# A change to a kernel

A Trainium2 kernel in raw Bass. Each change is traced through the code before it is run; then its result is given, and at the end why.

## The inputs

From the reference program:

~~~python
kernel_name = 'mk_seq_preln_d1_jaxref_r4_f90dc3'
~~~

The reference program's inputs, by name, type and shape:

~~~text
L0_attn_x: float32 [4, 1024, 256]
L0_attn_time_maa_k: float32 [1, 1, 256]
L0_attn_time_maa_v: float32 [1, 1, 256]
L0_attn_time_maa_r: float32 [1, 1, 256]
L0_attn_time_maa_g: float32 [1, 1, 256]
L0_attn_time_decay: float32 [16, 1]
L0_attn_time_faaaa: float32 [16, 1]
L0_attn_Wr: float32 [256, 256]
L0_attn_Wk: float32 [256, 256]
L0_attn_Wv: float32 [256, 256]
L0_attn_Wg: float32 [256, 256]
L0_attn_Wo: float32 [256, 256]
L0_attn_ln_w: float32 [256]
L0_attn_ln_b: float32 [256]
L0_ffn_gate_w: float32 [8, 256]
L0_ffn_w1: float32 [8, 256, 896]
L0_ffn_w2: float32 [8, 896, 256]
L0_ffn_w3: float32 [8, 256, 896]
~~~

## The kernel

This version passes the check below. Parts that the changes do not touch are left out, as marked.

~~~python
from contextlib import ExitStack
import numpy as np
import concourse.bass as bass
from concourse import mybir
F32 = mybir.dt.float32
F32R = mybir.dt.float32r
I32 = mybir.dt.int32
U32 = mybir.dt.uint32
ALU = mybir.AluOpType
ACT = mybir.ActivationFunctionType
AX_X = mybir.AxisListType.X
P = 128
# ... lines 13 to 18 left out
TPS = 2
W = TPS * Q
# ... lines 21 to 42 left out
ROWS = 3
# ... lines 44 to 80 left out
    def wait(self, eng, sem, per=1, more=0):
        v = self.count(per, more)
        if self.reg is None:
            if v > 0:
                eng.wait_ge(sem, v)
        else:
            assert per * (self.least + self.const) + more > 0
            eng.wait_ge(sem, v)
            if eng in At.alone:
                eng.sem_inc(At.alone[eng], 1)
    def valid(self, n):
        return self.reg is not None or 0 <= self.const < n
class Chain:
# ... lines 94 to 103 left out
    def reset(self):
        if self.n:
            self.sync()
            self.eng.sem_inc(self.sem, -self.n)
            self.n = 0
# ... lines 109 to 158 left out
class Kept:
    def __init__(self, nc, sb):
# ... lines 161 to 163 left out
        self.gated = [sb(f"gated{k}", [P, CW]) for k in range(2)]
# ... lines 165 to 196 left out
def phase_a(nc, sb, ps, ctx, sem, ident, x, maa, decay_row, decay_ch, u_row, weights, lnw, lnb, gateT, disp, out,
# ... lines 198 to 246 left out
    gT = [sb(f"gT{k}", [P, KT, W]) for k in range(2)]
# ... lines 248 to 256 left out
    zg = sb("zg", [P, KT, W])
# ... lines 258 to 276 left out
    before = [sb(f"before{r}", [P, TPS + 1, E]) for r in range(2)]
# ... lines 278 to 285 left out
    pS = ps("pS", [P, BANDS, KT, 2, Q])
# ... lines 287 to 305 left out
    rT_ready, kT_ready, v_ready, gT_ready = sem("rT_ready"), sem("kT_ready"), sem("v_ready"), sem("gT_ready")
# ... lines 307 to 313 left out
    z_ready, zg_ready, wo_done = sem("z_ready"), sem("zg_ready"), sem("wo_done")
# ... lines 315 to 320 left out
    count_done, slot_ready, sent = sem("count_done"), sem("slot_ready"), [sem(f"sent{k}") for k in range(ROWS)]
    dve_chain, pool_chain = sem("dve_chain"), sem("pool_chain")
# ... lines 323 to 336 left out
    def wait(eng, s, n):
        if n > 0:
            eng.wait_ge(s, n)
# ... lines 340 to 347 left out
    def on_sync(sp):
# ... lines 349 to 360 left out
        sp.dma_start(zg[:], weights[5].rearrange("(k p) c -> p k c", p=P)).then_inc(wo_in, 16)
# ... lines 362 to 389 left out
    def on_gpsimd(pool):
        chain = Chain(pool, pool_chain)
# ... lines 392 to 397 left out
        chain.add(nc.gpsimd.affine_select(out=cut_off[:], in_=cut_off[:], compare_op=ALU.is_gt, fill=FAR,
                                          base=0, pattern=[[1, Q]], channel_multiplier=-1))
# ... lines 400 to 402 left out
        def tables():
# ... lines 404 to 416 left out
            chain.reset()
            nc.gpsimd.engine_nop().then_inc(set_pool, 1)
        def empty_rows():
            chain.link(nc.gpsimd.memset(empty, 0.0))
            chain.link(nc.gpsimd.tensor_copy(empty[:, :, ROW - 1].bitcast(I32), empty_i[:]))
            chain.reset()
            nc.gpsimd.engine_nop().then_inc(set_pool, 1)
        def norm(b, ready, mv, nmean, var, rstd, shift, used, out_ready):
            pool.wait_ge(ready, b + 1)
            pool.wait_ge(set_pool, 1)
            chain.add(nc.gpsimd.tensor_scalar(nmean[:], mv[:, :, 0], -1.0, None, ALU.mult))
# ... lines 428 to 430 left out
            nc.gpsimd.tensor_tensor(shift[:], nmean[:], rstd[:], ALU.mult).then_inc(out_ready, 1)
        def norm1(b):
            if 0 <= b < STEPS:
                wait(pool, std_ready, b)
                norm(b, stat1_ready, mv1, nmean1, var1, rstd1, shift1, xn_ready, rstd1_ready)
                nc.gpsimd.tensor_tensor(std_all[:, b, :], var1[:], rstd1[:], ALU.mult).then_inc(std_ready, 1)
        def norm2(b):
            if 0 <= b < STEPS:
                wait(pool, lexp_ready, b)
                norm(b, stat2_ready, mv2, nmean2, var2, rstd2, shift2, xn2_ready, rstd2_ready)
                pool.wait_ge(lmax_ready, b + 1)
                nc.gpsimd.tensor_tensor(nbias[:], nlmax[:], rstd2[:], ALU.mult).then_inc(bias_ready, 1)
        def decayed_r(b):
            if 0 <= b < STEPS:
# ... lines 445 to 448 left out
                nc.gpsimd.tensor_tensor(
                    r_dec[:].rearrange("p k (t i) -> p k t i", i=Q), rT[:].rearrange("p k (t i) -> p k t i", i=Q),
                    rdecay[:].unsqueeze(2).to_broadcast([P, KT, TPS, Q]), ALU.mult).then_inc(rdec_ready, 1)
        def mixed_g(b):
            if 0 <= b < STEPS:
# ... lines 454 to 457 left out
                for k in range(KT):
                    chain.add(nc.gpsimd.tensor_scalar(mixed[3][:, k, :], diff[:, k, :], maa_sb[:, 3, k:k + 1], None, ALU.mult))
# ... lines 460 to 462 left out
            if 0 <= i < NPIECE:
                m, q = i // WP, i % WP
                pool.wait_ge(whi_ready, i + 1)
                nc.gpsimd.tensor_tensor(split.piece(1, m, q), raw_piece(wraw[m % 2], m, q), split.piece(0, m, q).bitcast(F32),
                                        ALU.subtract).then_inc(wlo_ready, 1)
        def scatter(b, tiles=range(TPS)):
            if 0 <= b < STEPS:
                r = b % ROWS
                if tiles[0] == 0:
                    if b == 0:
                        pool.wait_ge(empty_out, 16 * 2 * E)
                    wait(pool, sent[r], SENT * (b // ROWS))
                    pool.wait_ge(xn2_ready, b + 1)
                    chain.add(nc.gpsimd.tensor_copy(row[r][:, :, ROW - 1].bitcast(I32), tok[:, TPS * b:TPS * (b + 1)]))
                    pool.wait_ge(slot_ready, b + 1)
                    chain.sync()
                for t in tiles:
                    for k in range(2):
                        nc.gpsimd.indirect_dma_start(
                            disp, bass.IndirectOffsetOnAxis(ap=slot_i[r][:, t, k:k + 1], axis=0),
                            row[r][:, t, :], None,
                            bounds_check=E * SLOTS - 1, oob_is_err=False).then_inc(sent[r], 16)
        def gated(b):
            if 0 <= b < STEPS:
                pool.wait_ge(z_ready, b + 1)
                pool.wait_ge(gT_ready, b + 1)
                wait(pool, wo_done, b)
                if b == 0:
                    pool.wait_ge(fold_done, 1)
                nc.gpsimd.tensor_tensor(zg[:], z[:], gT[b % 2][:], ALU.mult).then_inc(zg_ready, 1)
        def early_index():
            pool.wait_ge(rows_in, 16)
            nc.gpsimd.tensor_copy(kept.index[:, EARLY_T], kept.xtok[:, EARLY_T, ROW - 1].bitcast(I32)).then_inc(index_early, 1)
        for c in range(-3, TAIL):
            norm2(c - 2)
            mixed_g(c + 1)
            gated(c - 1)
            if c < TAIL - 1:
                scatter(c - 4, range(0, 1))
            decayed_r(c + 1)
            if c == -1:
                empty_rows()
            if c < TAIL - 1:
                scatter(c - 4, range(1, TPS))
            weight_low(c - 6)
            if c >= TAIL - 2:
                scatter(c - 3)
            norm1(c + 3)
            if c == -3:
                tables()
            chain.reset()
        norm2(13)
# ... lines 515 to 530 stand in the diff
    def on_scalar(act):
        for dst, src in ((lam_row, decay_row), (lam_ch, decay_ch)):
            nc.scalar.dma_start(dst[:], src).then_inc(decay_in, 16)
        act.wait_ge(decay_in, 32)
        nc.scalar.activation(lam_row[:], lam_row[:], ACT.Exp)
        nc.scalar.activation(lam_ch[:], lam_ch[:], ACT.Exp).then_inc(set_act, 1)
        def mask_table():
            act.wait_ge(set_dve, 1)
            nc.scalar.activation(dmask[:], dmask[:], ACT.Exp).then_inc(set_act, 1)
        def decay_tables():
            for k in range(KT):
                nc.scalar.activation(rdecay[:, k, :], colf[:], ACT.Exp, scale=lam_ch[:, k:k + 1])
            nc.scalar.activation(kdecay[:], lam_row[:], ACT.Exp, scale=rest[:, 0:1])
            nc.scalar.activation(sdecay[:], lam_ch[:], ACT.Exp, scale=-float(Q)).then_inc(set_act, 1)
        def normed2(b):
            if 0 <= b < STEPS:
                act.wait_ge(rstd2_ready, b + 1)
                wait(act, sent[b % ROWS], SENT * (b // ROWS))
                for t in range(TPS):
                    ins = nc.scalar.activation(row[b % ROWS][:, t, 0:C], x1[b % 2][:, t, :], ACT.Identity,
                                               scale=rstd2[:, t:t + 1], bias=shift2[:, t:t + 1])
                ins.then_inc(xn2_ready, 1)
        def receptance(b):
            if 0 <= b < STEPS:
                act.wait_ge(proj_done[0], b + 1)
                wait(act, rdec_ready, b)
                nc.scalar.copy(rT[:], pA[:]).then_inc(rT_ready, 1)
        def pairs(b):
            if 0 <= b < STEPS:
                act.wait_ge(proj_done[0], b + 1)
                if b == 0:
                    act.wait_ge(set_dve, 2)
                wait(act, att_done, TPS * b)
                for e in range(2):
                    ins = nc.scalar.activation(r_pair[:, :, e, :], pA[:], ACT.Copy, scale=parity[:, e:e + 1])
                ins.then_inc(pair_ready, 1)
        def key(b):
            if 0 <= b < STEPS:
                act.wait_ge(proj_done[1], b + 1)
                wait(act, att_done, TPS * b)
                wait(act, kt_done, b)
                nc.scalar.copy(kT[:], pB[:]).then_inc(kT_ready, 1)
        def folded():
            act.wait_ge(fold_done, 1)
            act.wait_ge(late_in, 16 * NLATE)
            nc.scalar.copy(WO[:, :, C:C + E], p_fold).then_inc(fold_ready, 1)
        def keep_logits(b):
            if 0 <= b < STEPS:
                act.wait_ge(logit_done, b + 1)
                wait(act, sum_ready, b - 1)
                nc.scalar.copy(xg[b % 2][:], p_logit).then_inc(xg_ready, 1)
        def keep_y(b):
# ... lines 583 to 593 left out
        def logit_exp(b):
            if 0 <= b < STEPS:
                act.wait_ge(bias_ready, b + 1)
                act.wait_ge(sum_ready, b + 1)
                wait(act, took_ready, b)
                for t in range(TPS):
                    ins = nc.scalar.activation(lexp[:, t, :], logit[:, t, :], ACT.Exp, scale=rstd2[:, t:t + 1], bias=nbias[:, t:t + 1])
                ins.then_inc(lexp_ready, 1)
# ... lines 602 to 648 left out
        def gate(b):
            if 0 <= b < STEPS:
                act.wait_ge(proj_done[3], b + 1)
                wait(act, zg_ready, b - 1)
                nc.scalar.activation(gT[b % 2][:], pB[:], ACT.Gelu).then_inc(gT_ready, 1)
        def scaled(b):
            if 0 <= b < STEPS:
# ... lines 656 to 658 left out
                wait(act, zg_ready, b)
# ... lines 660 to 662 left out
                ins.then_inc(z_ready, 1)
# ... lines 664 to 666 left out
        def early_gate(f):
            act.wait_ge(h_done, f + 1)
            wait(act, hid_ready, f - 1)
            nc.scalar.activation(kept.gated[f % 2][:], early_p1[f % 2], ACT.Silu).then_inc(gated_ready, 1)
        def early_hidden_hi(f):
            act.wait_ge(hid_ready, f + 1)
            nc.scalar.copy(kept.hh[:, f, :], kept.hid[f % 2][:]).then_inc(hh_ready, 1)
        for c in range(-2, TAIL):
            group_log(c - 1)
            value(c)
            if c == 0:
                folded()
            turned1(c + 1)
            group_rstd(c - 1)
            logit_exp(c - 2)
            gate(c)
            normed1(c + 2)
            scaled(c - 1)
            normed2(c - 2)
            receptance(c + 1)
            pairs(c + 1)
            if c == -1:
                mask_table()
            key(c + 1)
            if c == -1:
                decay_tables()
            square_y(c)
            weight_high(c - 4)
            keep_y(c)
            column(c + 1)
            keep_logits(c + 1)
        group_log(14)
        value(15)
        group_rstd(14)
        scaled(14)
        logit_exp(13)
        normed2(13)
        gate(15)
        square_y(15)
        keep_y(15)
        early_hi(0)
        early_hi(1)
        group_log(15)
        group_rstd(15)
        scaled(15)
        logit_exp(14)
        early_gate(0)
        early_gate(1)
        early_hidden_hi(0)
        normed2(14)
        early_hidden_hi(1)
# ... lines 718 to 726 stand in the diff
        early_gate(5)
        early_hidden_hi(5)
        early_gate(6)
        early_hidden_hi(6)
    def on_vector(dve):
        chain = Chain(dve, dve_chain)
        dve.wait_ge(set_pool, 1)
        chain.link(nc.vector.tensor_copy(lag[:], lag_i[:]))
        chain.add(nc.vector.scalar_tensor_tensor(lag[:], lag[:], 0.0, cut_off[:], ALU.min, ALU.add))
        chain.add(nc.vector.tensor_copy(colf[:], col_i[:]))
        chain.add(nc.vector.tensor_copy(rest[:], rest_i[:]))
        chain.add(nc.vector.memset(state[0][:], 0.0))
        chain.reset()
        def decay_logs():
            dve.wait_ge(set_act, 1)
            for lam in (lam_ch, lam_row):
                chain.add(nc.vector.tensor_scalar(lam[:], lam[:], LAM_MAX, LAM_MIN, ALU.min, ALU.max))
            chain.sync()
            nc.vector.tensor_tensor(dmask[:], lam_row[:].unsqueeze(2).to_broadcast([P, H, Q]),
                                    lag[:].unsqueeze(1).to_broadcast([P, H, Q]), ALU.mult).then_inc(set_dve, 1)
        def center_v():
            dve.wait_ge(proj_in[2], 16)
            wv4 = WV.rearrange("p k (h n) -> p (k h) n", n=N)
            chain.link(nc.vector.reduce_sum(vmean[:], wv4, axis=AX_X))
            chain.link(nc.vector.tensor_scalar(vmean[:], vmean[:], 1.0 / N, None, ALU.mult))
            nc.vector.tensor_tensor(wv4, wv4, vmean[:].unsqueeze(2).to_broadcast([P, KT * H, N]), ALU.subtract).then_inc(set_dve, 1)
        def center_gate():
            dve.wait_ge(gate_summed, 1)
            for k in range(KT):
                ins = nc.vector.scalar_tensor_tensor(gate_sb[:, k, :], p_gsum, -1.0 / C, gate_sb[:, k, :], ALU.mult, ALU.add)
            ins.then_inc(gate_ready, 1)
        def head_parity():
            dve.wait_ge(set_pool, 2)
            nc.vector.reduce_sum(parity[:], blockdiag[:].rearrange("p (m a n) -> p a m n", a=2, n=N)[:, :, :, 0],
                                 axis=AX_X).then_inc(set_dve, 1)
            dve.wait_ge(set_dve, 2)
        def slot_tables():
            chain.link(nc.vector.tensor_copy(base0[:], base_i[:]))
            chain.add(nc.vector.tensor_scalar(limit[:], base0[:], float(CAP), None, ALU.add))
            chain.add(nc.vector.tensor_scalar(early_end[:], base0[:], float(CHUNKS[EARLY][1] * P), None, ALU.add))
            chain.link(nc.vector.tensor_scalar(before[0][:, 0, :], base0[:], 1.0 / P, None, ALU.mult))
        def bonus(half):
            dve.wait_ge(late_in, 16 * NLATE)
            dve.wait_ge(set_act, 2)
            for h in range(half * H // 2, (half + 1) * H // 2):
                ins = nc.vector.scalar_tensor_tensor(dmask[:, h, :], ident[:], u_sb[:, h:h + 1], dmask[:, h, :],
                                                     ALU.mult, ALU.add)
            chain.link(ins)
        def stats1(b):
            if 0 <= b < STEPS:
                dve.wait_ge(x_in[b % RING], 16 * (b // RING + 1))
# ... lines 778 to 793 left out
        def mixing(b, k):
            if 0 <= b < STEPS:
                dve.wait_ge(diff_ready, b + 1)
                wait(dve, proj_done[k], b)
                if b == 0:
                    dve.wait_ge(maa_in, 16)
                for c in range(KT):
                    ins = nc.vector.scalar_tensor_tensor(mixed[k][:, c, :], diff[:, c, :], maa_sb[:, k, c:c + 1],
                                                         xT[b % 2][:, c, 1:], ALU.mult, ALU.add)
                ins.then_inc(mixed_ready[k], 1)
        def decayed_k(b):
            if 0 <= b < STEPS:
                dve.wait_ge(kt_done, b + 1)
                wait(dve, kv_done, b)
                if b == 0:
                    dve.wait_ge(set_act, 3)
                nc.vector.tensor_tensor(k_dec[:].rearrange("p t (h n) -> p t h n", n=N),
                                        p_k.rearrange("p t (h n) -> p t h n", n=N),
                                        kdecay[:].unsqueeze(1).unsqueeze(3).to_broadcast([P, TPS, H, N]),
                                        ALU.mult).then_inc(kdec_ready, 1)
        def mask(b, t, g):
            if 0 <= b < STEPS:
                dve.wait_ge(att_done, TPS * b + t + 1)
                wait(dve, intra_done[g], TPS * b + t)
                nc.vector.tensor_tensor(attm[g][:], pS[:, :, g // 2, g % 2, :], group_mask(g), ALU.mult).then_inc(attm_ready[g], 1)
        def masked_kv(b):
            if 0 <= b < STEPS:
                dve.wait_ge(kv_done, b + 1)
                wait(dve, state_ready, TPS * b)
                nc.vector.tensor_tensor(
                    kvm[:].rearrange("p t c (a n) -> p (t c) a n", a=2), p_kv.rearrange("p t c (a n) -> p (t c) a n", a=2),
                    parity[:].unsqueeze(1).unsqueeze(3).to_broadcast([P, TPS * KT, 2, N]), ALU.mult).then_inc(kvm_ready, 1)
        def state_a(b):
            if 0 <= b < STEPS:
                dve.wait_ge(kvm_ready, b + 1)
                wait(dve, state_ready, TPS * b)
                wait(dve, across_done, TPS * b)
                for k in range(KT):
                    ins = nc.vector.scalar_tensor_tensor(state[1][:, k, :], state[0][:, k, :], sdecay[:, k:k + 1], kvm[:, 0, k, :],
                                                         ALU.mult, ALU.add)
                ins.then_inc(state_ready, 1)
        def state_b(b):
            if 0 <= b < STEPS:
                dve.wait_ge(state_ready, TPS * b + 1)
                dve.wait_ge(across_done, TPS * b + 1)
                if b % SPB == SPB - 1:
                    nc.vector.memset(state[0][:], 0.0).then_inc(state_ready, 1)
                    return
                for k in range(KT):
                    ins = nc.vector.scalar_tensor_tensor(state[0][:, k, :], state[1][:, k, :], sdecay[:, k:k + 1], kvm[:, 1, k, :],
                                                         ALU.mult, ALU.add)
                ins.then_inc(state_ready, 1)
        def normed_y(b):
            if 0 <= b < STEPS:
                dve.wait_ge(grstd_ready, b + 1)
# ... lines 849 to 854 stand in the diff
                wait(dve, x1_out[b % 2], 16 * (b // 2))
                wait(dve, xn2_ready, b - 1)
                for t in range(TPS):
                    ins = nc.vector.tensor_tensor(x1[b % 2][:, t, :], x_ring[:, b % RING, t, :], p_o[t][:, 0:C], ALU.add)
                ins.then_inc(x1_ready, 1)
        def logit_sum(b):
            if 0 <= b < STEPS:
                dve.wait_ge(xg_ready, b + 1)
                dve.wait_ge(std_ready, b + 1)
                wait(dve, lexp_ready, b)
                for t in range(TPS):
                    ins = nc.vector.scalar_tensor_tensor(logit[:, t, :], xg[b % 2][:, t, :], std_all[:, b, t:t + 1], p_o[t][:, C:C + E],
                                                         ALU.mult, ALU.add)
                ins.then_inc(sum_ready, 1)
        def stats2(b):
            if 0 <= b < STEPS:
                dve.wait_ge(x1_ready, b + 1)
                wait(dve, rstd2_ready, b)
                for t in range(TPS):
                    chain.add(nc.vector.bn_stats(st2[:, t, :], x1[b % 2][:, t, :]))
                chain.sync()
                for t in range(TPS):
                    ins = nc.vector.bn_aggr(mv2[:, t, :], st2[:, t, :])
                ins.then_inc(stat2_ready, 1)
        def logit_max(b):
            if 0 <= b < STEPS:
                dve.wait_ge(sum_ready, b + 1)
                wait(dve, bias_ready, b)
                nc.vector.reduce_max(nlmax[:], logit[:], axis=AX_X, negate=True).then_inc(lmax_ready, 1)
        def best_two(b):
            if 0 <= b < STEPS:
                prob = row[b % ROWS][:, :, C:C + E]
                dve.wait_ge(lexp_ready, b + 1)
                wait(dve, sent[b % ROWS], SENT * (b // ROWS))
                chain.link(nc.vector.reduce_sum(lsum[:], lexp[:], axis=AX_X))
                chain.link(nc.vector.reciprocal(lrec[:], lsum[:]))
                chain.link(nc.vector.tensor_tensor(prob, lexp[:], lrec[:].unsqueeze(2).to_broadcast([P, TPS, E]), ALU.mult))
                for t in range(TPS):
                    chain.add(nc.vector.max(two[:, t, :], prob[:, t, :]))
                chain.sync()
                chain.link(nc.vector.memset(two[:, :, 2:8], -2.0))
                for t in range(TPS):
                    chain.add(nc.vector.match_replace(mark[:, t, :], two[:, t, :], prob[:, t, :], -1.0))
                chain.sync()
                wait(dve, count_done, b - 1)
                chain.link(nc.vector.tensor_scalar(took[b % 2][:], mark[:], 0.0, None, ALU.is_lt))
        def tally(b):
            if 0 <= b < STEPS:
                r = b % 2
                last = b % SPB == SPB - 1
                chain.link(nc.vector.tensor_tensor(before[r][:, 1, :], before[r][:, 0, :], took[r][:, 0, :], ALU.add))
                following = before[r][:, 2, :] if last else before[1 - r][:, 0, :]
                wait(dve, count_done, b)
                nc.vector.tensor_tensor(following, before[r][:, 1, :], took[r][:, 1, :], ALU.add).then_inc(took_ready, 1)
                dve.wait_ge(took_ready, b + 1)
        def slots(b):
            if 0 <= b < STEPS:
                r = b % 2
                dve.wait_ge(count_done, b + 1)
                chain.link(nc.vector.tensor_tensor(over[:], p_count, limit[:].unsqueeze(1).to_broadcast([P, TPS, E]), ALU.is_gt))
                chain.link(nc.vector.scalar_tensor_tensor(slotf[:], over[:], DROP, p_count, ALU.mult, ALU.add))
                if b % SPB == SPB - 1:
                    chain.link(nc.vector.tensor_tensor(base[:], p_total, limit[:], ALU.min))
                    if b == EARLY_B:
                        chain.link(nc.vector.tensor_tensor(base[:], base[:], early_end[:], ALU.max))
                    chain.add(nc.vector.tensor_scalar(limit[:], base[:], float(CAP), None, ALU.add))
                    chain.add(nc.vector.tensor_scalar(before[1 - r][:, 0, :], base[:], 1.0 / P, None, ALU.mult))
                chain.link(nc.vector.tensor_tensor(slotf[:], slotf[:], took[r][:], ALU.mult))
                for t in range(TPS):
                    chain.add(nc.vector.max(slot_top[:, t, :], slotf[:, t, :]))
                chain.sync()
                wait(dve, sent[b % ROWS], SENT * (b // ROWS))
                nc.vector.tensor_copy(slot_i[b % ROWS][:], slot_top[:, :, 0:2]).then_inc(slot_ready, 1)
# ... lines 928 to 931 left out
        def early_weight():
            dve.wait_ge(rows_in, 16)
            nc.vector.tensor_scalar(kept.weight[:, EARLY_T], kept.xtok[:, EARLY_T, C], 1.0, None, ALU.mult).then_inc(weight_early, 1)
        def early_hidden(f):
            dve.wait_ge(gated_ready, f + 1)
            wait(dve, hl_ready, f - 1)
            nc.vector.tensor_tensor(kept.hid[f % 2][:], kept.gated[f % 2][:], early_p3[f % 2], ALU.mult).then_inc(hid_ready, 1)
        def early_hidden_lo(f):
            dve.wait_ge(hh_ready, f + 1)
            nc.vector.tensor_tensor(kept.hl[:, f, :], kept.hid[f % 2][:], kept.hh[:, f, :].bitcast(F32),
                                    ALU.subtract).then_inc(hl_ready, 1)
        for c in range(-3, TAIL):
            mixing(c + 1, 1)
            if c == -1:
                decay_logs()
                head_parity()
            normed_y(c - 1)
            state_a(c)
            mask(c, 1, 0)
            mask(c, 1, 1)
            mask(c, 1, 2)
            mask(c, 1, 3)
            state_b(c)
            stats1(c + 3)
            if c == -3:
                center_gate()
            mixing(c + 1, 2)
            if c == -1:
                center_v()
            residual(c - 1)
            logit_sum(c - 1)
            slots(c - 3)
            logit_max(c - 1)
            stats2(c - 1)
            if c == -1:
                bonus(0)
            decayed_k(c + 1)
            if c == -1:
                bonus(1)
            best_two(c - 2)
            tally(c - 2)
            mask(c + 1, 0, 0)
            mask(c + 1, 0, 1)
            mask(c + 1, 0, 2)
            mask(c + 1, 0, 3)
            if c == -1:
                slot_tables()
            shifted(c + 2)
            masked_kv(c + 1)
            mixing(c + 2, 0)
            chain.reset()
        state_a(15)
        normed_y(14)
        mask(15, 1, 0)
        mask(15, 1, 1)
        mask(15, 1, 2)
# ... lines 988 to 1024 stand in the diff
        chain.reset()
        early_hidden(5)
        early_hidden_lo(5)
        early_hidden(6)
        early_hidden_lo(6)
        nc.vector.tensor_tensor(taken[:], base[:], base0[:], ALU.subtract).then_inc(taken_ready, 1)
        dve.wait_ge(taken_ready, 1)
    def on_tensor(pe):
        pe.wait_ge(set_pool, 1)
        def gate_sums():
            pe.wait_ge(gate_in, 16)
            for k in range(KT):
                ins = nc.tensor.matmul(p_gsum, ones[:], gate_sb[:, k, :], start=(k == 0), stop=(k == KT - 1))
            ins.then_inc(gate_summed, 1)
        def fold():
            pe.wait_ge(wo_in, 16)
            pe.wait_ge(gate_ready, 1)
            for m in range(KT):
                for k in range(KT):
                    ins = nc.tensor.matmul(p_fold[:, m, :], zg[:, k, m * P:(m + 1) * P], gate_sb[:, k, :],
                                           start=(k == 0), stop=(k == KT - 1))
            ins.then_inc(fold_done, 1)
        def project(b, k, dst):
            if b == 0:
                pe.wait_ge(proj_in[k], 16)
            for m in range(KT):
                for c in range(KT):
                    ins = nc.tensor.matmul(dst[:, m, :], w_in_sb[k][:, c, m * P:(m + 1) * P], mixed[k][:, c, :],
                                           start=(c == 0), stop=(c == KT - 1))
            ins.then_inc(proj_done[k], 1)
        def project_r(b):
            if 0 <= b < STEPS:
                pe.wait_ge(mixed_ready[0], b + 1)
                wait(pe, kvm_ready, b)
                project(b, 0, pA)
        def project_k(b):
            if 0 <= b < STEPS:
                pe.wait_ge(mixed_ready[1], b + 1)
                wait(pe, gT_ready, b)
                project(b, 1, pB)
        def project_v(b):
            if 0 <= b < STEPS:
                pe.wait_ge(mixed_ready[2], b + 1)
                pe.wait_ge(rT_ready, b + 1)
                pe.wait_ge(pair_ready, b + 1)
                if b == 0:
                    pe.wait_ge(set_dve, 3)
                for t in range(TPS):
                    for c in range(KT):
                        ins = nc.tensor.matmul(pA_tok[:, t, :], mixed[2][:, c, t * Q:(t + 1) * Q], WV[:, c, :],
                                               start=(c == 0), stop=(c == KT - 1))
# ... lines 1076 to 1112 left out
        def scores_a(b):
            if 0 <= b < STEPS:
                wait(pe, xg_ready, b + 1)
                wait(pe, sum_ready, b - 1)
                wait(pe, slot_ready, b - 3)
# ... lines 1118 to 1129 left out
                    if b == 0:
                        pe.wait_ge(fold_ready, 1)
                for c in range(KT):
                    for d in range(BANDS):
                        band = slice(d * 2 * N, (d + 1) * 2 * N)
                        ins = nc.tensor.matmul(pY[band, c, t * Q:(t + 1) * Q], state[t][band, c, :], r_dec[band, c, t * Q:(t + 1) * Q],
                                               start=(t == 0 and c == 0), stop=False, skip_group_check=True)
                ins.then_inc(across_done, 1)
        def within(b, t, g):
            if 0 <= b < STEPS:
                c, e = g // 2, g % 2
                pe.wait_ge(attm_ready[g], TPS * b + t + 1)
                for d in range(BANDS):
                    ins = nc.tensor.matmul(pY[d * 2 * N:(d + 1) * 2 * N, c, t * Q:(t + 1) * Q],
                                           v_pad[:, t, c * BANDS + d, e * 2:(e + 1) * 2, :].rearrange("p a n -> p (a n)"),
                                           attm[g][:, d, :], start=False, stop=(t == TPS - 1 and g == HGS - 1 and d == BANDS - 1),
                                           skip_group_check=True)
                ins.then_inc(intra_done[g], 1)
        def group_sums(b):
            if 0 <= b < STEPS:
                pe.wait_ge(ysq_ready, b + 1)
                wait(pe, x1_ready, b)
                wait(pe, sum_ready, b)
                if b == 0:
                    pe.wait_ge(set_pool, 2)
                for k in range(KT):
                    ins = nc.tensor.matmul(pX[:, k, :], blockdiag[:], ysq[:, k, :], start=True, stop=True)
                ins.then_inc(ssum_done, 1)
        def project_o(b):
            if 0 <= b < STEPS:
                pe.wait_ge(zg_ready, b + 1)
                pe.wait_ge(xT_ready, min(b + 3, STEPS))
                pe.wait_ge(attm_ready[HGS - 1], min(TPS * b + 4, TPS * STEPS))
                for t in range(TPS):
                    for c in range(KT):
                        ins = nc.tensor.matmul(p_o[t], zg[:, c, t * Q:(t + 1) * Q], WO[:, c, :],
                                               start=(c == 0), stop=(c == KT - 1))
                ins.then_inc(wo_done, 1)
        def logits(b):
            if 0 <= b < STEPS:
                pe.wait_ge(xT_ready, b + 1)
                wait(pe, attm_ready[HGS - 1], TPS * b)
                wait(pe, xg_ready, b)
                if b == 0:
                    pe.wait_ge(gate_ready, 1)
                for t in range(TPS):
                    for c in range(KT):
                        ins = nc.tensor.matmul(p_logit[:, t, :], xT[b % 2][:, c, 1 + t * Q:1 + (t + 1) * Q], gate_sb[:, c, :],
                                               start=(c == 0), stop=(c == KT - 1))
                ins.then_inc(logit_done, 1)
        def count(b):
            if 0 <= b < STEPS:
                r = b % 2
                n = TPS + (b % SPB == SPB - 1)
                pe.wait_ge(took_ready, b + 1)
                pe.wait_ge(attm_ready[HGS - 1], min(TPS * b + 8, TPS * STEPS))
                nc.tensor.matmul(pS[:, 1, 0, 0, 0:n * E], ones[:], before[r][:, 0:n, :].rearrange("p t e -> p (t e)"), start=True, stop=False)
                nc.tensor.matmul(pS[:, 1, 0, 0, 0:TPS * E], tri[:], took[r][:].rearrange("p t e -> p (t e)"),
                                 start=False, stop=True).then_inc(count_done, 1)
        def early_turn(i):
            pe.wait_ge(rows_in, 16)
            if i == 0:
                pe.wait_ge(kvm_ready, STEPS)
            else:
                pe.wait_ge(gT_ready, STEPS)
            for a in range(CHUNKS[EARLY][1]):
                ins = nc.tensor.transpose(early_turned[i][:, a * P:(a + 1) * P],
                                          kept.xtok[:, EARLY_T.start + a, i * P:(i + 1) * P], ident[:])
            ins.then_inc(turned, 1)
        def early_up(f):
            if f == 0:
                pe.wait_ge(xl_ready, KT)
                pe.wait_ge(wlo_ready, 2 * WP)
                pe.wait_ge(attm_ready[HGS - 1], TPS * STEPS)
                pe.wait_ge(y_ready, STEPS)
                pe.wait_ge(ysq_ready, STEPS)
            wait(pe, hid_ready, f - 1)
            for m, dst in ((0, early_p1[f % 2]), (1, early_p3[f % 2])):
                for kt in range(KT):
                    wcut = slice(kt * F + f * P, kt * F + (f + 1) * P)
                    nc.tensor.matmul(dst, split.up[0][m][:, wcut], kept.xh[:, kt, early_cols], start=(kt == 0), stop=False)
                    nc.tensor.matmul(dst, split.up[0][m][:, wcut], kept.xl[:, kt, early_cols], start=False, stop=False)
                    ins = nc.tensor.matmul(dst, split.up[1][m][:, wcut], kept.xh[:, kt, early_cols], start=False, stop=(kt == KT - 1))
            ins.then_inc(h_done, 1)
        gate_sums()
        for c in range(-1, TAIL):
            scores_a(c)
            across(c, 0)
            turn1(c + 1)
            project_g(c)
            outer(c)
            within(c, 0, 0)
            within(c, 0, 1)
            within(c, 0, 2)
            within(c, 0, 3)
            scores_b(c)
            project_r(c + 1)
            project_k(c + 1)
            across(c, 1)
            within(c, 1, 0)
            within(c, 1, 1)
            within(c, 1, 2)
            within(c, 1, 3)
            count(c - 3)
            project_o(c - 1)
            logits(c + 1)
            if c == -1:
                project_v(0)
                turn_k(0)
                fold()
            else:
                turn_k(c + 1)
                group_sums(c)
                project_v(c + 1)
        scores_a(15)
        across(15, 0)
        project_g(15)
        outer(15)
        within(15, 0, 0)
        scores_b(15)
        within(15, 0, 1)
        within(15, 0, 2)
        within(15, 0, 3)
        across(15, 1)
        within(15, 1, 0)
        within(15, 1, 1)
        within(15, 1, 2)
        count(12)
        within(15, 1, 3)
        project_o(14)
        early_turn(0)
        early_turn(1)
        group_sums(15)
        count(13)
        early_up(0)
        early_up(1)
        project_o(15)
        early_up(2)
        count(14)
        early_up(3)
        early_up(4)
        early_up(5)
        count(15)
        early_up(6)
    return on_sync, on_gpsimd, on_scalar, on_vector, on_tensor
def phase_b(nc, sb, ps, ctx, sem, ident, split, wraw, w1, w2, w3, taken, disp, out, kept):
    xtok, xh, xl, gated, hid = kept.xtok, kept.xh, kept.xl, kept.gated, kept.hid
    weight = [kept.weight, sb("weight1", [P, ST])]
    index = [kept.index, sb("index1", [P, ST], I32)]
    hh = [kept.hh, sb("hh1", [P, FT, CW], F32R)]
    hl = [kept.hl, sb("hl1", [P, FT, CW], F32R)]
    ysb = kept.ysb
    banks_in_order = {n: ps(n, [P, 512]) for n in ("py0", "p1_1", "p3_1", "p3_0", "pt0", "pt1", "py1", "p1_0")}
    p1, p3, py, pt = [[banks_in_order[f"{n}{k}"] for k in range(2)] for n in ("p1_", "p3_", "py", "pt")]
    rows_in, rows_used = [sem(f"rows_in{k}") for k in range(3)], sem("rows_used")
    w_in = [sem(f"w_in{k}") for k in range(2)]
    whi_ready, wlo_ready = sem("whi_ready"), sem("wlo_ready")
    turned, xh_ready, xl_ready = sem("turned"), sem("xh_ready"), sem("xl_ready")
    weight_ready, index_ready = sem("weight_ready"), sem("index_ready")
    h_done, gated_ready, hid_ready = sem("h_done"), sem("gated_ready"), sem("hid_ready")
    hh_ready, hl_ready = sem("hh_ready"), sem("hl_ready")
    ffn_done, ysb_ready, low_ready = sem("ffn_done"), sem("ysb_ready"), sem("low_ready")
    sent = [sem(f"sent{k}") for k in range(ROWS)]
    weight_early, index_early = sem("weight_early"), sem("index_early")
    added = [sem(f"added{k}") for k in range(NY)]
    taken_ready, x1_out = sem("taken_ready"), [sem(f"x1_out{k}") for k in range(2)]
    HPE = NCH * FT
    TB = 2 * NCH - 1
    rows_view = disp.rearrange("(e t p) c -> e p t c", e=E, p=P)
    w_view = expert_views(w1, w3, w2)
    def row_of(view, e):
        i = e.count()
        return view[i] if e.reg is None else view[bass.ds(i, 1)].squeeze(0)
    def pair(e):
        u = e.const % 2
        return e - u, u
    def where_taken(eng, e, tiles, work, other):
        i = e.count()
        n = eng.value_load(taken[0:1, i:i + 1] if e.reg is None else taken[0:1, bass.ds(i, 1)])
        with eng.If(n > tiles * P):
            work()
        with eng.Else():
            other()
    def pass_over(eng, e, *signals):
        for s, at, per, by in signals:
            e.wait(eng, s, per, at)
            eng.sem_inc(s, by)
    def run(first, step, last):
        first(At(0))
        for e in range(1, E - 1):
# ... lines 1320 to 1429 left out
    def on_scalar(act):
# ... lines 1431 to 1443 left out
        def gate(e, c, f, tiles):
# ... lines 1445 to 1449 left out
            nc.scalar.activation(gated[k][:, 0:w], p1[k][:, 0:w], ACT.Silu).then_inc(gated_ready, 1)
# ... lines 1451 to 1556 left out
    def on_vector(dve):
# ... lines 1558 to 1561 left out
        def keep_weight(e):
# ... lines 1563 to 1567 left out
            nc.vector.tensor_scalar(weight[e.const % 2][:], src, 1.0, None, ALU.mult).then_inc(weight_ready, 1)
            e.wait(dve, weight_ready, 1, 1)
            dve.sem_inc(rows_used, 1)
        def hidden_value(e, c, f, tiles):
# ... lines 1572 to 1576 left out
            nc.vector.tensor_tensor(hid[k][:, 0:w], gated[k][:, 0:w], p3[k][:, 0:w], ALU.mult).then_inc(hid_ready, 1)
# ... lines 1578 to 1592 left out
        def sum_out(e, t):
# ... lines 1594 to 1596 left out
            nc.vector.scalar_tensor_tensor(ysb[j % NY][:], py[j % 2][:, 0:C], weight[e.const % 2][:, t:t + 1], ysb[j % NY][:],
                                           ALU.mult, ALU.add).then_inc(ysb_ready, 1)
# ... lines 1599 to 1634 left out
        def first(e):
# ... lines 1636 to 1644 left out
            for cut in LATE_T:
                ins = nc.vector.tensor_scalar(weight[0][:, cut], xtok[:, cut, C], 1.0, None, ALU.mult)
# ... lines 1647 to 1832 left out
~~~

## The check

Each version is built for the chip and then run in the instruction-level simulator with its race detector on. The run must end, and the outputs must be finite and agree with the reference within bounds. A version can fail by a data race, a semaphore race, a deadlock, NaN or inf, wrong values, a read of memory that it has not written, or a refusal by the build. The simulator fills memory that was never written with NaN and refuses most reads of bytes that still belong to an earlier tile.

## Change 1, to the kernel above

~~~diff
--- before.py
+++ after.py
@@ -515,16 +515,17 @@
         gated(14)
         weight_low(10)
         weight_low(9)
-        scatter(12)
+        scatter(12, range(0, 1))
+        norm2(14)
+        scatter(12, range(1, TPS))
         chain.reset()
-        norm2(14)
-        gated(15)
-        scatter(13)
+        scatter(13, range(0, 1))
+        norm2(15)
+        scatter(13, range(1, TPS))
         chain.reset()
         early_index()
-        norm2(15)
+        scatter(14)
         weight_low(11)
-        scatter(14)
         chain.reset()
         scatter(15)
         chain.reset()
@@ -718,9 +719,9 @@
         early_gate(2)
         weight_high(11)
         early_hidden_hi(2)
+        logit_exp(15)
         early_gate(3)
         early_hidden_hi(3)
-        logit_exp(15)
         early_gate(4)
         normed2(15)
         early_hidden_hi(4)
@@ -849,6 +850,11 @@
                 dve.wait_ge(y_ready, b + 1)
                 wait(dve, z_ready, b)
                 nc.vector.tensor_tensor(yn[:], y[:], grstd[:], ALU.mult).then_inc(yn_ready, 1)
+        def gated_last(b):
+            dve.wait_ge(z_ready, b + 1)
+            dve.wait_ge(gT_ready, b + 1)
+            wait(dve, wo_done, b)
+            nc.vector.tensor_tensor(zg[:], z[:], gT[b % 2][:], ALU.mult).then_inc(zg_ready, 1)
         def residual(b):
             if 0 <= b < STEPS:
                 dve.wait_ge(wo_done, b + 1)
@@ -988,37 +994,37 @@
         mask(15, 1, 3)
         best_two(13)
         tally(13)
-        slots(12)
-        chain.reset()
         residual(14)
         logit_sum(14)
         early_lo(0)
+        slots(12)
+        chain.reset()
         early_lo(1)
         logit_max(14)
         stats2(14)
         slots(13)
         chain.reset()
         normed_y(15)
+        gated_last(15)
         best_two(14)
         tally(14)
         early_hidden(0)
         residual(15)
         logit_sum(15)
+        logit_max(15)
         early_hidden(1)
-        logit_max(15)
         stats2(15)
-        chain.reset()
         early_hidden_lo(0)
         early_hidden_lo(1)
-        early_hidden(2)
         slots(14)
         chain.reset()
+        early_hidden(2)
         early_weight()
         early_hidden_lo(2)
+        best_two(15)
+        tally(15)
         early_hidden(3)
         early_hidden_lo(3)
-        best_two(15)
-        tally(15)
         early_hidden(4)
         early_hidden_lo(4)
         slots(15)
~~~

### Trace

1. Hunks in order.
 - Pool tail: `scatter(12)` and `scatter(13)` are split around `norm2(14)` and `norm2(15)`; `gated(15)` goes; `weight_low(11)` follows `scatter(14)`. Touched: row, slot_i, sent[0..2], rstd2, nbias, zg.
 - ACT tail: `logit_exp(15)` goes before `early_gate(3)`. Touched: lexp, lexp_ready.
 - DVE definition: new `gated_last`, which writes zg from z and gT[b % 2] and increments zg_ready.
 - DVE tail: `slots(12)` and its reset move behind `residual(14)`, `logit_sum(14)`, `early_lo(0)`; `gated_last(15)` follows `normed_y(15)`; `logit_max(15)` moves up one place; the reset after `stats2(15)` goes; `early_hidden(2)` moves behind `slots(14)`; `best_two(15)` and `tally(15)` move before `early_hidden(3)`.

2. Split scatter. With `range(0, 1)`, tiles[0] is 0, so the waits on sent, xn2_ready and slot_ready run and the token copy is synced by `chain.sync()`. With `range(1, TPS)`, tiles[0] is 1, so only the DMAs for t=1 are issued, later on the same queue. Both halves use the slot_i and row data already waited for. sent[r] still receives 2 x 2 DMAs of 16. The loop itself uses this split.

3. Can Pool stall between the halves? `norm2(14)` needs stat2_ready 15 from `stats2(14)`, which DVE issues before `slots(13)`, and lmax_ready 15 from `logit_max(14)`. `scatter(12, range(0, 1))` needs slot_ready 13 from `slots(12)`, earlier still. `norm2(15)` needs lexp_ready 15, stat2_ready 16 and lmax_ready 16. `stats2(15)` precedes `slots(14)` on DVE, and nothing printed before it needs the second half of scatter 13. `slots(14)` waits sent[2], filled by steps 2, 5, 8, 11. No cycle is found here.

4. `gated_last(15)`: is the new increment of zg_ready ordered with Pool's? `wait(dve, wo_done, b)` asks wo_done >= 15, which `project_o(14)` gives after `pe.wait_ge(zg_ready, b + 1)`, that is 15. So Pool's fifteenth increment has been seen before DVE adds the sixteenth. The same wo_done wait covers overwriting zg. z_ready >= 16 and gT_ready >= 16 cover z and gT[1]. The operands are SBUF tiles and legal for VectorE. `scaled(15)` waits zg_ready 15, given by Pool's `gated(14)`, so DVE does not wait on itself. The handover closes on wo_done.

5. ACT move. `logit_exp(15)` needs bias_ready 16 (`norm2(15)`), sum_ready 16 and took_ready 15 (`tally(14)`). All come from code ahead of `best_two(15)` on DVE. ACT's preceding `early_hidden_hi(2)` needs hid_ready 3 from `early_hidden(2)`, which DVE reaches after `slots(14)`. `slots(14)` needs count_done 15; `count(14)` follows `early_up(2)`, which needs hid_ready 1, already given. `early_gate(3)` after `logit_exp(15)` feeds `early_hidden(3)`, which stands after `tally(15)`. No cycle in the printed lines.

6. Now the moved `slots(12)`. It waits `dve.wait_ge(count_done, b + 1)`, 13, then reads p_count in the `is_gt` operation and again in `scalar_tensor_tensor`. `count(b)` writes one place for every b: `pS[:, 1, 0, 0, 0:n * E]`. The line naming p_count is left out, but count_done is incremented only by these matmuls and slots waits on it for p_count, so it is taken as that region. It has one buffer, so `count(13)` must come after the reads in `slots(12)`. What orders this?

7. In the steady loop the line is `wait(pe, slot_ready, b - 3)` in scores_a: before `count(c-3)` it asks that slots through c-4 have run. For c = 15 it asks slot_ready 12, that is slots 0..11, which protects `count(12)` only. There is no scores_a(16), so `count(13)` must be covered by something else.

8. PE order after `count(12)`: `within(15, 1, 3)`, `project_o(14)`, `early_turn(0)`, `early_turn(1)`, `group_sums(15)`, `count(13)`. The waits with values:
 - within: attm_ready[3] >= 32, from `mask(15, 1, 3)`.
 - project_o(14): zg_ready 15 (Pool's `gated(14)`, issued before `scatter(12)`), xT_ready 16, attm_ready[3] 32.
 - early_turn: rows_in 16, kvm_ready 16, gT_ready 16 (ACT `gate(15)`).
 - group_sums(15): ysq_ready 16, x1_ready 15, sum_ready 15.
 - count(13): took_ready 14, attm_ready[3] >= min(34, 32) = 32.

9. Before the change, DVE issued `slots(12)` ahead of `residual(14)` and `logit_sum(14)`. x1_ready 15 and sum_ready 15 come from these two, and slots' p_count readers are followed by chain links, so those waits in group_sums also implied that the reads were over. After the change both increments come before `slots(12)`. took_ready 14 comes from `tally(13)`, earlier again.

10. Does ysq_ready 16 or rows_in bring the order back? ACT reaches `square_y(15)` through `scaled(14)`, `logit_exp(13)`, `normed2(13)` (sent[1] for steps 1, 4, 7, 10) and `gate(15)` (zg_ready 14). None of these printed waits needs slots(12). The body of square_y and the load behind rows_in are left out. But `early_lo(0)` now stands ahead of `slots(12)` on DVE; by its name it makes the low part of what `early_turn(0)` turned and `early_hi(0)` copied. If rows_in or ysq_ready depended on slots(12), that chain would hang rather than be safe.

11. Timing on that reading: ACT issues `early_hi(0)` after `square_y(15)`, so while DVE is held at `early_lo(0)` PE already has every signal for `group_sums(15)` and `count(13)`. PE therefore can, and most likely does, write p_count while or before DVE reads it. count_done 14 also satisfies the >= 13 wait, so DVE has no guard. If the two overlap, it is also TensorE write against VectorE read on one bank and quadrant, for which the Trainium skill's PSUM page says the hardware does not arbitrate.

12. Other counts, briefly. `count(14)` follows `project_o(15)`, which needs zg_ready 16 from `gated_last(15)`, and DVE issues that after `slots(13)`: ordered. `count(15)` needs took_ready 16 from `tally(15)`, which follows `slots(14)`: ordered. Only the pair 12/13 lost its edge. The removed reset after `stats2(15)` only lets the chain count run on until the reset after `slots(14)`.

13. Weighing. Handover of zg, the scatter splits and the ACT move close. The missing edge between the reads of `slots(12)` and the write of `count(13)` stays open on every schedule. Wrong slots for step 12 would follow in the values, but the race detector should report the unordered PSUM access first. The forecast is a data race on p_count.

Verdict before the run: it fails with a data race (chance of passing: 4 in 100).

### Result

The version failed with a data race.

~~~text
PsumBankConflict: PSUM bank conflict (core 0): PE WRITE(pS) and the earlier DVE READ(pS) both use PSUM bank 5, partitions 0-31, and nothing orders them: the earlier instruction is DVE instruction #816 and engine PE is only synchronized with DVE instructions through #814.
Prior Instruction I-7191 : DVE TensorTensor wait:S[count_done]>=13 out=[dt.float32@over_set:[[16, 128], [1, 16]]] in=[dt.float32@pS_set+512:[[2048, 128], [1, 16]], dt.float32@limit_set:[[8, 128], [0, 2], [1, 8]]] op=AluOpType.is_gt  update:S[dve_chain]++1
Current Instruction I-11291 :  PE Matmult wait:S[attm_ready3]>=32 out=[dt.float32@pS_set+512:[[2048, 128], [1, 16]]] in=[dt.float32@before1_set:[[24, 128], [1, 16]], dt.float32@ones_set:[[128, 128], [1, 128]]] start_tensor_calc=True stop_tensor_calc=False tile_size=(128, 128) tile_position=(0, 0) 
~~~

## Trying a fix

Steps 6 to 11 found this. I-7191, waiting count_done>=13, is the first p_count read of `slots(12)`; I-11291, with attm_ready3>=32 and before1_set, is the opening matmul of `count(13)`, both in bank 5 at pS_set+512. `count` must wait for `slot_ready`.

~~~diff
--- before.py
+++ after.py
@@ -1190,4 +1190,5 @@
                 pe.wait_ge(took_ready, b + 1)
                 pe.wait_ge(attm_ready[HGS - 1], min(TPS * b + 8, TPS * STEPS))
+                wait(pe, slot_ready, b)
                 nc.tensor.matmul(pS[:, 1, 0, 0, 0:n * E], ones[:], before[r][:, 0:n, :].rearrange("p t e -> p (t e)"), start=True, stop=False)
                 nc.tensor.matmul(pS[:, 1, 0, 0, 0:TPS * E], tri[:], took[r][:].rearrange("p t e -> p (t e)"),
~~~

`count(13)` now waits for slot_ready 13, incremented after both reads in `slots(12)`. That call needs only count_done 13, old sends and, through `early_lo(0)`, PE work issued before `count(13)`, so no cycle appears. In the loop `scores_a` already asks the same count; `slots(b)` adds its increment after `count(b)`, so none races. What remains is a second fault behind left-out lines, such as the omitted bodies of `early_lo` or `early_hi`. Chance of passing: 88 in 100.

The patched version passed the check.

The pass confirms the missing edge from `slots(12)` to `count(13)`, with no second fault shown; the patched version was not run on a chip. The patch cures the fault and keeps every line of the change. It gives up PE running past `count(13)` before `slots(12)` ends. A wait for `slot_ready` 13 directly before the tail's `count(13)` would also do. The forecast's dependence through `early_lo(0)` is a guess at a left-out body. Its "needs only" also passes over `residual(14)` and `logit_sum(14)`, which stand ahead of `slots(12)` on DVE and wait, among others, for `wo_done` 15 and `lexp_ready` 14; neither of these needs `count(13)` by the printed lines.

## Why change 1 failed

The rule is from the Trainium skill's PSUM page: two engines on one bank and quadrant must be ordered. Before the change, program order on DVE put `slots(12)` ahead of the increments that `group_sums(15)` awaits, and so ahead of `count(13)`. The hardware does not arbitrate: on a chip the accesses could collide, with an error and wrong data, or the counts could be overwritten before they are read; that was not run.

The trace in hindsight. Steps 7 to 9 decided it. Step 5 is false where it says of `bias_ready`, `sum_ready` and `took_ready` "All come from code ahead of `best_two(15)` on DVE": `bias_ready` 16 is incremented by Pool in `norm2(15)`, behind `scatter(13, range(0, 1))`, which needs `slot_ready` 14. The no-cycle conclusion there stands, since `slots(13)` comes earlier on DVE.

Step 6 took the region of `p_count` from a left-out line, and the message confirms it. Step 9 rested on the left-out Chain body. Steps 10 and 11 guessed at `square_y`, `early_hi` and `early_lo`; the message settles that no edge reached the read, but not what those bodies wait for. The pass of the patched version shows that they close no cycle with the new wait. Step 11 also held it most likely that PE writes while or before DVE reads; the message lists the DVE read as the earlier access, so it does not bear out a write before the read.

To carry over. When a reader of a reused buffer is moved later, check whether the next writer's order came only from waits on neighbouring work; in PSUM, check every other engine's access to the same bank and quadrant. In an unrolled tail, check also whether the loop's explicit guard still covers the last writers.
